# A change to a kernel

A Trainium2 kernel in Tile. Each change is traced through the code before it is run; then its result is given, and at the end why.

## The inputs

The reference program's inputs, by name, type and shape:

~~~text
L0_attn_x: float32 [4, 512, 128]
L0_attn_wq: float32 [128, 128]
L0_attn_wk: float32 [128, 128]
L0_attn_wv: float32 [128, 128]
L0_attn_wgq: float32 [128, 64]
L0_attn_wgk: float32 [128, 64]
L0_attn_wgv: float32 [128, 64]
L0_attn_r_out_w: float32 [64, 128]
L0_attn_gate_local_w: float32 [16, 8]
L0_attn_gate_remote_w: float32 [16, 8]
L0_attn_w_out: float32 [128, 128]
L0_ffn_w_gate: float32 [352, 128]
L0_ffn_w_up: float32 [352, 128]
L0_ffn_w_down: float32 [128, 352]
L1_attn_w_q: float32 [128, 1024]
L1_attn_w_k: float32 [128, 1024]
L1_attn_w_v: float32 [128, 1024]
L1_attn_w_u: float32 [1024, 128]
L1_attn_b_u: float32 [128]
L1_ffn_w1_w: float32 [512, 128]
L1_ffn_w1_s: float32 [512]
L1_ffn_w2_w: float32 [512, 128]
L1_ffn_w2_s: float32 [512]
L1_ffn_h1_w: float32 [512, 512]
L1_ffn_h1_s: float32 [512]
L1_ffn_h2_w: float32 [512, 512]
L1_ffn_h2_s: float32 [512]
L1_ffn_w3_w: float32 [128, 512]
L1_ffn_w3_s: float32 [128]
L2_attn_Wqkv: float32 [128, 384]
L2_attn_Wproj: float32 [128, 128]
L2_attn_lambda_q1: float32 [64]
L2_attn_lambda_k1: float32 [64]
L2_attn_lambda_q2: float32 [64]
L2_attn_lambda_k2: float32 [64]
L2_ffn_Wqkv: float32 [6, 128, 3072]
L2_ffn_q_scale: float32 [6, 64]
L2_ffn_k_scale: float32 [6, 64]
L2_ffn_Wo: float32 [6, 1024, 128]
L2_ffn_ln_g: float32 [6, 128]
L2_ffn_ln_b: float32 [6, 128]
L2_ffn_W1: float32 [6, 128, 682]
L2_ffn_b1: float32 [6, 682]
L2_ffn_W2: float32 [6, 341, 128]
L2_ffn_b2: float32 [6, 128]
L3_attn_A: float32 [128, 16, 16]
L3_attn_Bp: float32 [128, 16]
L3_attn_Cp: float32 [128, 16]
L3_attn_Dp: float32 [128]
L3_attn_Wg: float32 [128, 128]
L3_attn_bg: float32 [128]
L3_attn_gamma: float32 [128]
L3_attn_beta: float32 [128]
L3_ffn_wqkv: float32 [2, 128, 1536]
L3_ffn_q_scale: float32 [2, 64]
L3_ffn_k_scale: float32 [2, 64]
L3_ffn_wo: float32 [2, 512, 128]
L3_ffn_ln_g: float32 [2, 128]
L3_ffn_ln_b: float32 [2, 128]
L3_ffn_w1: float32 [2, 128, 682]
L3_ffn_b1: float32 [2, 682]
L3_ffn_w2: float32 [2, 341, 128]
L3_ffn_b2: float32 [2, 128]
~~~

## The kernel

This version passes the check below. Parts that the changes do not touch are left out, as marked.

~~~python
import math
from contextlib import ExitStack
import numpy as np
import concourse.bass as bass
import concourse.tile as tile
from concourse import mybir
F32 = mybir.dt.float32
BF16 = mybir.dt.bfloat16
AF = mybir.ActivationFunctionType
ALU = mybir.AluOpType
AX = mybir.AxisListType
PSUM = bass.MemoryType.PSUM
DRAM = bass.MemoryType.DRAM
B, S, D = 4, 512, 128
NTOK = B * S
NT = S // 128
# ... lines 17 to 20 left out
HID = 341
HID_TILES = ((0, 128), (128, 128), (256, 85))
L2F = dict(depth=6, heads=16, window=32)
L3F = dict(depth=2, heads=8, window=64)
NCOLS = 13
class Net:
    def __init__(self, tc, ctx, a, out):
        self.tc, self.nc, self.a, self.out = tc, tc.nc, a, out
        self.ctx, nc = ctx, self.nc
        self.pool = lambda name, bufs=1, **kw: tc.tile_pool(name=name, bufs=bufs, **kw)
# ... lines 31 to 36 left out
        self.mean = core[:, 128:256]
        self.flip = core[:, 256:384]
        self.row = core[0:4, 384:896].rearrange("k (q p) -> k q p", q=4)
        self.eps = self.keep.tile([128, 1], F32, name="eps")
        nc.vector.memset(self.eps, 1e-5)
        self.xn = self.keep.tile([128, NTOK], F32, name="xn")
        self.turn = 0
    def stream(self, src, s=None):
        stack = ExitStack()
        pool = stack.enter_context(self.pool("stream"))
        self.xT = pool.tile([128, NTOK], F32, name="xT")
        self.sT = pool.tile([128, NTOK], F32, name="sT")
        for b in range(B):
            self.nc.sync.dma_start(self.tok(self.xT, b), self.tok(src, b))
            if s is not None:
                self.nc.scalar.dma_start(self.tok(self.sT, b), self.tok(s, b))
        return stack
    def scratch(self):
        stack = ExitStack()
# ... lines 56 to 64 stand in the diff
        return hb
    @staticmethod
    def tok(t, b):
        return t[:, b * S : (b + 1) * S]
    def load(self, pool, src, shape=None, name=None, tag="", queue=None):
        t = pool.tile(list(shape or src.shape), F32, name=name, tag=tag or name)
        (queue or self.nc.sync).dma_start(t, src)
        return t
    def copy(self, out, in_):
        self.turn ^= 1
        if self.turn:
            self.nc.vector.tensor_copy(out, in_)
        else:
            self.nc.scalar.copy(out, in_)
    def S2(self):
        return self.psS.tile([128, 2, 512], F32, name="S", tag="S")
    def T(self):
        return self.psT.tile([128, 4, 128], F32, name="T", tag="T")
    def M(self):
        return self.psM.tile([128, 512], F32, name="M", tag="M")
    def mm(self, out, lhsT, rhs, start=True, stop=True):
        self.nc.tensor.matmul(out, lhsT, rhs, start=start, stop=stop)
# ... lines 87 to 89 left out
    def layernorm(self, dst, src, gamma=None, beta=None):
        nc = self.nc
        m = self.M()
        self.mm(m, self.mean, src)
        xc = self.tmp.tile([128, S], F32, name="ln_xc", tag="ln_xc")
        nc.vector.tensor_tensor(xc, src, m, ALU.subtract)
        sq = self.tmp.tile([128, S], F32, name="sq", tag="sq")
        nc.scalar.activation(sq, xc, AF.Square)
        v = self.T().rearrange("p a b -> p (a b)")
        for q in range(NT):
            self.mm(v[:, q : q + 1], sq[:, q * 128 : (q + 1) * 128], self.mean[:, 0:1])
        sd = self.small.tile([128, NT], F32, name="ln_sd", tag="ln_sd")
        nc.scalar.activation(sd, v[:, 0:NT], AF.Sqrt, bias=self.eps)
        rstd = self.small.tile([128, NT], F32, name="ln_r", tag="ln_r")
        nc.vector.reciprocal(rstd, sd)
        t = self.T()
        self.transpose(t[0:NT, 0, :], rstd)
        rows = self.small.tile([NT, 128], F32, name="ln_rows", tag="ln_rows")
        nc.vector.tensor_copy(rows, t[0:NT, 0, :])
        bc = self.M()
        for q in range(NT):
            self.mm(bc[:, q * 128 : (q + 1) * 128], self.row[:, q, :], rows)
        if gamma is None:
            nc.vector.tensor_tensor(dst, xc, bc, ALU.mult)
        else:
            nc.vector.scalar_tensor_tensor(xc, xc, gamma, bc, ALU.mult, ALU.mult)
            nc.gpsimd.tensor_scalar(dst, xc, beta, None, ALU.add)
    def norm_x(self):
        for b in range(B):
            self.layernorm(self.tok(self.xn, b), self.tok(self.xT, b))
    def combine(self, b, f, scale=1.0, last=False):
        nc = self.nc
        g = self.tmp.tile([128, S], F32, name="gate", tag="rot")
        nc.scalar.activation(g, f, AF.Silu, scale=scale)
# ... lines 124 to 135 left out
    def local_latent_attention(self):
        nc, a, tok = self.nc, self.a, self.tok
        scale = 1.0 / math.sqrt(8.0)
        with self.pool("l0c") as C, self.pool("l0w", 2) as W:
# ... lines 140 to 149 left out
            k0 = self.load(C, a["k_l0"], name="k_l0", queue=nc.scalar)
# ... lines 151 to 164 left out
            for b in range(B):
# ... lines 166 to 178 left out
                V = W.tile([128, NT, 128], F32, name="l0_V")
# ... lines 180 to 218 left out
                for q in range(NT):
# ... lines 220 to 226 left out
                    P = W.tile([128, 16, 160], F32, name="l0_P")
# ... lines 228 to 252 left out
                    for g in range(4):
                        PT = W.tile([128, 5, 128], F32, name="l0_PT")
# ... lines 255 to 290 left out
                    PT = W.tile([128, 4, 128], F32, name="l0_PLT")
# ... lines 292 to 402 left out
    def causal_attention(self):
        nc, a, tok = self.nc, self.a, self.tok
        scale = 1.0 / 64.0
        tiles = (((0, 3, 0),), ((1, 3, 0),), ((0, 2, 0), (0, 0, 384)), ((1, 2, 0), (1, 0, 384)), ((0, 1, 0), (1, 1, 256)))
        with self.pool("l1c") as C, self.pool("l1w", 2) as W, self.pool("l1p", 4) as PP, \
                self.pool("l1ps", 3, space=PSUM) as PS, self.pool("l1po", 2, space=PSUM) as PO:
            S2 = lambda: PS.tile([128, 2, 512], F32, name="S", tag="S")
# ... lines 410 to 415 left out
            def values(b):
                V = W.tile([128, NT, 1024], F32, name="l1_V")
                for t in range(NT):
                    p = S2()
                    for n in range(2):
                        self.mm(
                            p[:, n, :], tok(self.xn, b)[:, t * 128 : (t + 1) * 128], w[:, 2048 + 512 * n : 2560 + 512 * n]
                        )
                    self.copy(V[:, t, :], p.rearrange("p a b -> p (a b)"))
                return V
# ... lines 426 to 434 left out
            def softmax(QK, tile_):
# ... lines 436 to 441 left out
                P = PP.tile([128, 2, S], F32, name="l1_P")
# ... lines 443 to 471 left out
            def turn(P, PT, tile_):
                t = S2()
                tv = t.rearrange("p e (i q) -> p e i q", q=128)
                for i in range(4):
                    for e in range(2):
                        self.transpose(tv[:, e, i, :], P[:, e, 128 * i : 128 * i + 128])
                for u, q, c in tile_:
                    self.copy(PT[u][:, :, 0 : q + 1, 128 * q : 128 * q + 128], tv[:, :, c // 128 : c // 128 + q + 1, :])
            def weigh(PT, V, OT, hp):
                o = PO.tile([128, S], F32, name="o", tag="o")
                for k in range(NT):
                    for e in range(2):
                        h = 2 * hp + e
                        nc.tensor.matmul(
                            o[64 * e : 64 * e + 64, 128 * k :], V[:, k, 64 * h : 64 * h + 64], PT[:, e, k, 128 * k :],
                            start=k == 0, stop=True, skip_group_check=k > 0,
                        )
                self.copy(OT[:, hp, :], o)
            def finish(b, OT):
# ... lines 491 to 494 left out
            units = [(b, g, i) for b in range(B) for g in range(4) for i in range(5)]
            rows, quads, made = {}, {}, {}
# ... lines 497 to 501 left out
            for i in range(len(units) + 2):
# ... lines 503 to 507 left out
                if i >= 2:
                    b, g, t = units[i - 2]
                    if t == 0:
                        PT = [PP.tile([128, 2, NT, S], F32, name="l1_PT", bufs=3) for _ in range(2)]
                    turn(made.pop(i - 2), PT, tiles[t])
                    if t == 4:
                        for u in range(2):
                            weigh(PT[u], *rows[b], 2 * g + u)
                        if g == 3:
                            finish(b, rows[b][1])
    def ternary_ffn(self):
        nc, a = self.nc, self.a
        with self.pool("f1c") as C, self.pool("f1w", 2) as W:
            w1 = self.load(C, a["l1_w1T"], name="f1_w1")
            w2 = self.load(C, a["l1_w2T"], name="f1_w2")
# ... lines 523 to 526 left out
            for b in range(B):
                xb = self.tok(self.xn, b)
                h = W.tile([128, 4, S], F32, name="f1_ha")
                for t in range(4):
                    p = self.S2()
                    self.mm(p[:, 0, :], w1[:, t * 128 : (t + 1) * 128], xb)
                    self.mm(p[:, 1, :], w2[:, t * 128 : (t + 1) * 128], xb)
                    z = W.tile([128, S], F32, name="f1_z")
                    nc.scalar.activation(z, p[:, 0, :], AF.Silu, scale=sc[:, t : t + 1])
                    nc.vector.scalar_tensor_tensor(h[:, t, :], p[:, 1, :], sc[:, 4 + t : 5 + t], z, ALU.mult, ALU.mult)
                for i, w in enumerate((h1, h2)):
                    g = W.tile([128, 4, S], F32, name=f"f1_h{i}")
                    for t in range(4):
                        p = self.M()
# ... lines 541 to 543 left out
                        nc.scalar.activation(g[:, t, :], p, AF.Gelu, scale=sc[:, c : c + 1])
                    h = g
                p = self.M()
                for k in range(4):
                    self.mm(p, w3[:, k, :], h[:, k, :], k == 0, k == 3)
                self.combine(b, p, scale=sc[:, 16:17])
    def diff_attention(self):
        with ExitStack() as stack:
            pool = lambda name, bufs=1, **kw: stack.enter_context(self.pool(name, bufs, **kw))
            d = _DiffAttention(
                self, pool("l2c"), pool("l2w", 2), pool("l2p", 3), pool("l2ps", 3, space=PSUM), pool("l2po", 2, space=PSUM),
                pool("l2d", 2, space=DRAM),
            )
            for i in range(5):
                run = []
                if i < 4:
                    run.append((d.maxima(i), 28))
                if i:
                    run.append((d.outputs(i - 1), 28))
                merge(run)
            d.project()
# ... lines 565 to 581 stand in the diff
            cols = self.load(C, a["l3_cols"], name="l3_cols")
            blk = self.load(C, a["k_blk8"], name="l3_blk", queue=nc.scalar)
            wg = self.load(C, a["l3_WgT"], name="l3_wg")
            hpad = DR.tile([128, 640], F32, name="l3_hpad")
            with self.pool("l3h") as H, self.pool("l3a", 2) as A:
                p1 = A.tile([128, 16, 128], F32, name="l3_pow")
                nc.gpsimd.memset(p1, 0.0)
                av = a["L3_attn_A"].rearrange("(g e) n m -> e n g m", e=8)
# ... lines 590 to 593 left out
                p1T = A.tile([128, 16, 128], F32, name="l3_powT")
                for g in range(0, 16, 4):
# ... lines 596 to 598 left out
                    self.copy(p1T[:, g : g + 4, :], t)
# ... lines 600 to 602 left out
                while True:
                    per = min(16, 512 // m)
                    for g0 in range(0, 16, per):
                        p = self.M()
                        for j in range(per):
                            self.mm(p[:, j * m : (j + 1) * m], p1[:, g0 + j, :], W[:, g0 + j, 0:m])
                        self.copy(W[:, g0 : g0 + per, m : 2 * m], p[:, 0 : per * m].rearrange("p (g u) -> p g u", u=m))
# ... lines 610 to 612 left out
                    p2 = A.tile([128, 16, 128], F32, name="l3_pow")
                    p2T = A.tile([128, 16, 128], F32, name="l3_powT") if 2 * m < S else None
                    for g0 in range(0, 16, 4):
                        for dst, l, r in ((p2, p1T, p1), (p2T, p1, p1T)):
                            if dst is None:
                                continue
# ... lines 619 to 621 left out
                            self.copy(dst[:, g0 : g0 + 4, :], t)
# ... lines 623 to 625 left out
                nc.vector.tensor_tensor(
                    cm[:, :, 0:8], blk.unsqueeze(1).to_broadcast([128, 16, 8]),
                    bc[:, 1, :].unsqueeze(2).to_broadcast([128, 16, 8]), ALU.mult,
                )
                cm = cm.rearrange("p g c -> p (g c)")
                p = self.M()
# ... lines 632 to 636 left out
                nc.vector.tensor_scalar(h[:, 127:128], p[:, 0:1], cols[:, 0:1], 1.0, ALU.add, ALU.add)
                nc.sync.dma_start(hpad, h)
            with self.pool("l3w", 2) as W, self.pool("l3t", 3) as TP:
# ... lines 640 to 657 left out
                ys = C.tile([128, 16, 128], F32, name="l3_ys")
# ... lines 659 to 681 left out
    def run(self):
        with self.stream(self.a["xT"]):
            with self.scratch():
                self.norm_x()
                self.local_latent_attention()
                self.fp4_swiglu()
                self.norm_x()
            self.causal_attention()
            with self.scratch():
                self.ternary_ffn()
                self.norm_x()
            self.diff_attention()
            dram = self.ctx.enter_context(self.pool("dram", space=DRAM))
            away = [dram.tile([128, NTOK], F32, name=n) for n in ("away_x", "away_s")]
            for t, d in zip((self.xT, self.sT), away):
                self.nc.sync.dma_start(d, t)
        self.transformer("l2", consts="k_l2", **L2F)
        with self.stream(*away):
            with self.scratch():
                for b in range(B):
                    self.combine(b, self.tok(self.xn, b))
                self.norm_x()
                self.recurrence()
            self.transformer("l3", consts="k_l3", **L3F)
            with self.scratch():
                for b in range(B):
                    self.combine(b, self.tok(self.xn, b), last=True)
def merge(run):
    run, totals = [g for g, _ in run], [t for _, t in run]
    done = [0.0] * len(run)
    while run:
        i = min(range(len(run)), key=lambda k: done[k])
        try:
            done[i] += next(run[i]) / totals[i]
        except StopIteration:
            del run[i], done[i], totals[i]
class _DiffAttention:
    BANKS = (((0, 0, 0),), ((1, 0, 0),), ((0, 1, 0), (0, 3, 384)), ((1, 1, 0), (1, 3, 384)), ((0, 2, 0), (1, 2, 256)))
    def __init__(self, net, C, W, PP, PS, PO, DR):
        self.net, self.nc, self.W, self.PP, self.PS, self.PO, self.DR = net, net.nc, W, PP, PS, PO, DR
# ... lines 722 to 749 left out
        self.made = {}
    def S2(self):
        return self.PS.tile([128, 2, 512], F32, name="S", tag="S")
    def mask(self, out):
        self.nc.tensor.matmul(out, self.identb, self.later, start=False, stop=True, skip_group_check=True)
    def maxima(self, quarter):
        net, nc, W = self.net, self.nc, self.W
# ... lines 757 to 780 left out
        V = W.tile([128, 8, 128], F32, name="l2_V")
# ... lines 782 to 823 left out
        self.made[quarter] = QT, KT, V
        yield 1
    def outputs(self, quarter):
        net, nc = self.net, self.nc
        QT, KT, V = self.made.pop(quarter)
        scale = 1.0 / math.sqrt(8.0)
        def values(m, bank, P):
            for e, i, c in bank:
                n = 128 * (4 - i)
                for b in range(B):
                    x = 32 * (2 * (b % 2) + e)
                    nc.tensor.matmul(
                        o[b // 2][x : x + 32, S - n : S], V[:, 4 * (m // 2) + i, 32 * b : 32 * b + 32],
                        P[b // 2][:, b % 2, c : c + n], start=i == 0, stop=True, skip_group_check=i > 0,
                    )
        for m in range(4):
            g = m // 2
            o = [self.PO.tile([128, S], F32, name="o", tag="o") for _ in range(2)]
            ready = None
            for bank in self.BANKS:
# ... lines 844 to 852 left out
                P = []
                for u in range(2):
                    P.append(self.PP.tile([128, 2, S], F32, name="l2_P", bufs=6))
                    nc.scalar.activation(P[u], s[u], AF.Exp, scale=scale)
                    for _, _, c in bank:
                        d = P[u][:, :, c : c + 128]
# ... lines 859 to 861 left out
                yield 1
                if ready:
                    values(m, *ready)
                ready = bank, P
            values(m, *ready)
            yield 1
            t = self.S2()
            for u in range(2):
                os = self.W.tile([128, S], F32, name="l2_os")
                net.copy(os, o[u])
                for q in range(NT):
                    net.transpose(t[:, u, 128 * q : 128 * q + 128], os[:, 128 * q : 128 * q + 128])
            tv = t.rearrange("p u (x d) -> p (u x) d", d=32)
            r = self.W.tile([128, 32], F32, name="l2_r")
            nc.vector.reciprocal(r, tv[:, :, 8])
            second = r.rearrange("p (x e) -> p x e", e=2)[:, :, 1]
            nc.vector.tensor_scalar(second, second, self.neg_lam, None, ALU.mult)
            pr = self.W.tile([128, 32, 8], F32, name="l2_pr")
            nc.vector.tensor_tensor(pr, tv[:, :, 0:8], r.unsqueeze(2).to_broadcast([128, 32, 8]), ALU.mult)
            pv = pr.rearrange("p (u q b e) d -> p u q b e d", u=2, q=NT, b=2)
            f = 32 * quarter + 8 * m
            for u in range(2):
                nc.gpsimd.tensor_tensor(
                    self.att[:, 2 * u : 2 * u + 2, :, f : f + 8].rearrange("p b q d -> p q b d"),
                    pv[:, u, :, :, 0, :], pv[:, u, :, :, 1, :], ALU.add,
                )
            yield 1
    def project(self):
        net, nc = self.net, self.nc
        sT = net.sT.rearrange("p (b c q) -> p b c q", b=B, q=NT)
        for b in range(B):
            t = self.S2()
# ... lines 894 to 900 left out
            nc.vector.tensor_copy(y, t[:, 1, :])
            p = self.PO.tile([128, S], F32, name="o", tag="o")
            net.mm(p, self.wp, y)
            net.copy(sT[:, b].rearrange("p c q -> p q c"), p.rearrange("p (q c) -> p q c", q=NT))
class _Transformer:
    def __init__(self, net, pre, heads, window, pools, consts):
        self.net, self.nc, self.a, self.pre = net, net.nc, net.a, pre
        self.heads, self.W, self.inner = heads, window, heads * 64
# ... lines 909 to 915 stand in the diff
        self.cols = net.load(C, a[pre + "cols"], name=pre + "_cols")
        k = net.load(C, a[consts][:, 0:288], name=pre + "_k", queue=nc.scalar)
        self.sel, self.spread, self.cen = k[:, 0:32], k[:, 32:160], k[:, 160:288]
        n = NT // self.T
        self.mask = C.tile([128, n, 512], BF16, name=pre + "_mask")
        nc.gpsimd.dma_start(self.mask, a[consts][:, 288 : 288 + 512 * n].rearrange("p (t n) -> p t n", t=n))
        self.identb = C.tile([128, 128], BF16, name=pre + "_identb")
        nc.vector.tensor_copy(self.identb, net.ident)
        self.ve = [C.tile([128, self.NU, 1024 // self.NB], F32, name=f"{pre}_ve{i}") for i in range(2)]
        for i in range(2 if self.split else 1):
# ... lines 926 to 932 stand in the diff
    def first(self):
# ... lines 934 to 939 stand in the diff
        return self.cols[:, l * NCOLS + i : l * NCOLS + i + 1]
    def part(self, kind, l, gp):
        key = kind, l, gp
        if key not in self.weights:
            nc, a, pre = self.nc, self.a, self.pre
            if kind == "qk":
                t = self.WT.tile([128, 1024], F32, name=pre + "_wqk", bufs=2)
                nc.sync.dma_start(t, a[pre + "Wqkv"][l][:, 1024 * gp : 1024 * (gp + 1)])
            elif kind == "v":
                t = self.WT.tile([128, 512], F32, name=pre + "_wv", bufs=2)
                c = 2 * self.inner + 512 * gp
                nc.sync.dma_start(t, a[pre + "Wqkv"][l][:, c : c + 512])
            else:
                t = self.WT.tile([128, 4, 128], F32, name=pre + "_wo", bufs=2)
                nc.sync.dma_start(t, a[pre + "Wo"][l][512 * gp : 512 * (gp + 1)].rearrange("(t p) n -> p t n", p=128))
            self.weights[key] = t
        return self.weights[key]
    def tables(self, l, i):
        if ("tab", l, i) not in self.weights:
            nc, pre = self.nc, self.pre
            tab = self.TB.tile([128, 2, 2, S], F32, name=pre + "_tab")
            nc.scalar.dma_start(tab, self.a["k_rot_" + pre][:, 4 * i : 4 * i + 4, :].rearrange("p (m h) s -> p m h s", m=2))
            for h in range(2):
                v = tab[:, :, h, :]
                nc.vector.tensor_scalar(v, v, self.col(l, 9 + 2 * i + h), None, ALU.mult)
            self.weights["tab", l, i] = tab
        return self.weights["tab", l, i]
    def ff_weights(self, l):
        if ("ff", l) not in self.weights:
            nc, a, pre, WT = self.nc, self.a, self.pre, self.WT
            w1 = WT.tile([128, 2 * HID], F32, name=pre + "_w1", bufs=1)
            nc.sync.dma_start(w1, a[pre + "W1"][l])
            w2 = WT.tile([128, 3, 128], F32, name=pre + "_w2", bufs=1)
            for j, (k0, rows) in enumerate(HID_TILES):
                nc.sync.dma_start(w2[0:rows, j, :], a[pre + "W2"][l, k0 : k0 + rows])
            self.weights["ff", l] = w1, w2
        return self.weights["ff", l]
# ... lines 977 to 1026 stand in the diff
        vo = self.VP.tile([128, n, 1024 // self.NB], F32, name=self.pre + "_vo")
        step = 1024 // (1024 // self.NB)
        for u0 in range(0, n, step):
            p = self.S2()
            pv = p.rearrange("p a (b c) -> p (a b) c", c=1024 // self.NB)
            for u in range(u0, u0 + step):
# ... lines 1033 to 1044 stand in the diff
            nc.sync.dma_start(ve[lo:hi, 1:n, :], vo[lo:hi, 0 : n - 1, :])
            if tp:
                nc.sync.dma_start(ve[lo:hi, 0, :], self.last_vo[lo:hi, n - 1, :])
        self.last_vo = vo
        return vo
    def window(self, c):
        W, odd = self.W, S // 2
# ... lines 1052 to 1060 stand in the diff
        for t in range(T):
            for g in range(2):
                for h in range(2):
                    for bl in range(self.NB):
                        for e in range(2):
                            r = slice(32 * (2 * j + e), 32 * (2 * j + e) + 32)
                            c = self.NB * (T * tp + t) + bl
                            k0, step = self.window(c)
                            kt = qk[gp, g, 1][r, h, :]
                            kw = bass.AP(kt.tensor, kt.offset + k0, [list(kt.ap[0]), [step, 2], [1, W]])
                            net.nc.tensor.matmul(
                                sv[W * bl : W * bl + W, e, t, g, :].rearrange("p (s k) -> p s k", s=2),
                                qk[gp, g, 0][r, h, W * c : W * c + W], kw,
# ... lines 1074 to 1080 stand in the diff
        nc.vector.tensor_reduce(mx, flat, axis=AX.X, op=ALU.max)
        P = self.PP.tile([128, T, 2, 2, 2 * W], F32, name=self.pre + "_P")
        Pv = P.rearrange("p t g e k -> p e (t g) k")
        for e in range(2):
            nc.vector.tensor_tensor(
                Pv[:, e], s[:, e, :].rearrange("p (n k) -> p n k", k=2 * W),
                mx[:, e * n // 2 : (e + 1) * n // 2].unsqueeze(2).to_broadcast([128, n // 2, 2 * W]), ALU.subtract,
            )
        Pf = P.rearrange("p t g e k -> p (t g e k)")
        nc.scalar.activation(Pf, Pf, AF.Exp, scale=8.0)
        rs = net.stat(n, "rs")
# ... lines 1092 to 1127 stand in the diff
                nc.vector.tensor_tensor(
                    On[:, :, e, :], o[:, e, :].rearrange("p (n d) -> p n d", d=64),
                    rv[:, :, e].unsqueeze(2).to_broadcast([128, 2 * T, 64]), ALU.mult,
                )
        else:
            nc.vector.tensor_tensor(
# ... lines 1134 to 1210 stand in the diff
    c = {}
    rows = np.zeros((128, 4, 128), f)
    for q in range(4):
        rows[q, q] = 1.0
    c["k_core"] = np.concatenate(
        [np.eye(128), np.full((128, 128), 1.0 / 128), np.eye(128)[::-1], rows.reshape(128, 512)], 1
    )
    j = np.arange(160)[None]
# ... lines 1219 to 1228 left out
    for name, t in (("l2", L2F), ("l3", L3F)):
        w = t["window"]
        sel = np.zeros((128, 32), f)
        spread = np.zeros((128, 128), f)
        for r in range(4):
            sel[32 * r : 32 * r + 32, r] = 1.0
            spread[r::32, 32 * r : 32 * r + 32] = 1.0
        cen = np.eye(128) - 1.0 / 128
# ... lines 1237 to 1246 left out
        c["k_" + name] = np.concatenate([sel, spread, cen, mask.reshape(128, -1)], 1)
        c["k_rot_" + name] = _rotary(w // 2, w)
    return {k: np.ascontiguousarray(v, dtype=f) for k, v in c.items()}
def _rotary(per_power, window):
# ... lines 1251 to 1257 left out
    scale = base[None].astype(np.float64) ** power[:, None].astype(np.float64)
    cos, sin = np.cos(freqs.astype(np.float64)), np.sin(freqs.astype(np.float64))
    order = t.astype(int).reshape(-1, 2, window).transpose(1, 0, 2).reshape(-1)
    q = [cos * scale, cos * scale, sin * scale, -sin * scale]
    k = [x[order] for x in (cos / scale, cos / scale, sin / scale, -sin / scale)]
# ... lines 1263 to 1284 left out
    for part in v:
# ... lines 1286 to 1306 left out
    for pre, src, names in (
        ("l2", "L2_ffn_", ("Wqkv", "Wo", "W1", "W2")),
        ("l3", "L3_ffn_", ("wqkv", "wo", "w1", "w2")),
    ):
# ... lines 1311 to 1332 left out
~~~

## The check

Each version is built for the chip and then run in the instruction-level simulator with its race detector on. The run must end, and the outputs must be finite and agree with the reference within bounds. A version can fail by a data race, a semaphore race, a deadlock, NaN or inf, wrong values, a read of memory that it has not written, or a refusal by the build. The simulator fills memory that was never written with NaN and refuses most reads of bytes that still belong to an earlier tile. Tile gives a tile its slot at its first write; tiles of one tag take their slots in the order in which the code first writes them, while other ready work may be reordered; a deadlock over slots is found when the kernel is built.

## Change 1, to the kernel above

~~~diff
--- before.py
+++ after.py
@@ -56,9 +56,9 @@
         self.tmp = stack.enter_context(self.pool("tmp", 2))
         self.psS, self.psT, self.psM = (stack.enter_context(self.pool(n, 2, space=PSUM)) for n in ("psS", "psT", "psM"))
         return stack
-    def shifted(self, yb, pool, bufs):
+    def shifted(self, yb, pool, name, bufs):
         nc = self.nc
-        hb = pool.tile([128, S], F32, name="hb", tag="hb", bufs=bufs)
+        hb = pool.tile([128, S], F32, name=name, tag=name, bufs=bufs)
         nc.gpsimd.memset(hb[64:128, 0:1], 0.0)
         nc.vector.tensor_copy(hb[0:64, :], yb[0:64, :])
         nc.vector.tensor_copy(hb[64:128, 1:S], yb[64:128, 0 : S - 1])
@@ -565,17 +565,13 @@
     def transformer(self, pre, depth, heads, window, consts):
         with ExitStack() as stack:
             pool = lambda name, bufs=1, **kw: stack.enter_context(self.pool(pre + name, bufs, **kw))
-            pools = [pool("ps", 3, space=PSUM), pool("pm", 2, space=PSUM), pool("c"), pool("tab", 3), pool("w")]
+            pools = [pool("ps", 2, space=PSUM), pool("pa", 1, space=PSUM), pool("pm", 2, space=PSUM), pool("c"), pool("tab", 3), pool("w")]
             pools += [pool("qk", 12 if heads == 16 else 8), pool("v", 2), pool("p", 2), pool("t", 2)]
             t = _Transformer(self, pre, heads, window, pools, consts)
             t.exp_tables()
             rows = [(l, b) for l in range(depth) for b in range(B)]
-            for i in range(len(rows) + 2):
-                run = []
-                for n, make in enumerate((t.queries_keys, t.attention, t.feed_forward)):
-                    if 0 <= i - n < len(rows):
-                        run.append((make(*rows[i - n]), t.weights_of[n]))
-                merge(run)
+            with self.tc.manual_schedule(engines={mybir.EngineType.PE}):
+                t.run(rows)
     def recurrence(self):
         nc, a = self.nc, self.a
         with self.pool("l3c") as C, self.pool("l3d", 1, space=DRAM) as DR:
@@ -909,7 +905,7 @@
         self.GP = heads // 8
         self.NB = 128 // window
         self.split = self.NB == 4
-        self.PS, self.PM, C, self.TB, self.WT, self.QK, self.VP, self.PP, self.TP = pools
+        self.PS, self.PA, self.PM, C, self.TB, self.WT, self.QK, self.VP, self.PP, self.TP = pools
         nc, a = self.nc, self.a
         self.T = 4 if self.split else 2
         self.NU = self.T * 64 // window
@@ -926,7 +922,7 @@
             for lo, hi in self.second():
                 nc.gpsimd.memset(self.ve[i][lo:hi, 0, :], 0.0)
         self.made, self.weights = {}, {}
-        self.weights_of = (10.0 * self.GP, 25.2 * self.GP if self.split else 25.0, 9.4)
+        self.ready = self.done = self.fed = 0
         self.y = net.xn
     def second(self):
         return ((32, 64), (96, 128)) if self.split else ((64, 128),)
@@ -934,6 +930,8 @@
         return ((0, 32), (64, 96)) if self.split else ((0, 64),)
     def S2(self):
         return self.PS.tile([128, 2, 512], F32, name="S", tag="S")
+    def A2(self):
+        return self.PA.tile([128, 2, 512], F32, name="A", tag="A")
     def M(self):
         return self.PM.tile([128, 512], F32, name="M", tag="M")
     def col(self, l, i):
@@ -977,50 +975,89 @@
     def exp_tables(self):
         tc = self.net.tc
         tc.keep_in_program_order(self.nc.scalar.preload_act_table_set("natural_log_exp_and_others"))
-    def queries_keys(self, l, b):
+    def run(self, rows):
+        n = len(rows)
+        passes = [self.queries_keys(rows), self.attention(rows), self.feed_forward(rows)]
+        at = [0.0, 1.0, 2.4]
+        held = [True, True, True]
+        while passes:
+            free = [i for i in range(len(passes)) if held[i] is True or held[i]()]
+            i = min(free, key=lambda k: at[k])
+            try:
+                got = next(passes[i])
+            except StopIteration:
+                del passes[i], at[i], held[i]
+                continue
+            held[i] = True
+            if callable(got):
+                held[i] = got
+            else:
+                at[i] += got
+    def queries_keys(self, rows):
         net, nc, W = self.net, self.nc, self.W
-        hb = net.shifted(net.tok(self.y, b), self.TP, 3)
-        hk = hb.rearrange("p (u s k) -> p s u k", s=2, k=W)
-        made = {}
-        self.made[l, b] = hb, made
-        for gp in range(self.GP):
+        piece = 0.86 / (10.2 * self.GP)
+        parts = [(n, l, b, gp) for n, (l, b) in enumerate(rows) for gp in range(self.GP)]
+        finish = None
+        for k, (n, l, b, gp) in enumerate(parts):
+            if gp == 0:
+                yield lambda: self.fed > n - B
+                hb = net.shifted(net.tok(self.y, b), self.TP, "hb", 2)
+                hk = hb.rearrange("p (u s k) -> p s u k", s=2, k=W)
+                self.made[l, b] = hb, {}
+            made = self.made[l, b][1]
+            yield lambda: self.done >= k - 2
             w = self.part("qk", l, gp)
-            n2 = self.M()
             sq = []
-            for i in range(2):
+            for x in range(4):
+                i, g = divmod(x, 2)
                 tab = self.tables(l, i)
-                for g in range(2):
-                    p = self.S2()
-                    for h in range(2):
-                        c = 128 * (4 * g + 2 * i + h)
-                        o = p[:, h, :]
-                        net.mm(o.rearrange("p (s u k) -> p s u k", s=2, k=W) if i else o, w[:, c : c + 128], hk if i else hb)
-                        yield 0.86
-                    sq.append(self.TP.tile([128, 2, S], F32, name="sqp", bufs=4))
-                    nc.scalar.activation(sq[-1], p, AF.Square)
-                    t = self.QK.tile([128, 2, S], F32, name=self.pre + "_qk")
-                    nc.vector.tensor_tensor(t, p, tab[:, 0], ALU.mult)
-                    m = self.TP.tile([128, 2, S], F32, name="rotp", bufs=1)
-                    nc.vector.tensor_tensor(m, p, tab[:, 1], ALU.mult)
-                    nc.gpsimd.tensor_tensor(t, t, m[:, ::-1, :], ALU.add)
-                    made[gp, g, i] = t
-            for h in range(2):
-                for x in range(4):
-                    net.mm(n2[32 * x : 32 * x + 32, :], self.sel, sq[x][:, h, :], h == 0, h == 1)
-                yield 1.0
-            rn = self.TP.tile([128, S], F32, name="rn", bufs=1)
-            nc.vector.tensor_scalar(rn, n2, 1e-24, None, ALU.max)
-            nc.scalar.activation(rn, rn, AF.Ln)
-            nc.scalar.activation(rn, rn, AF.Exp, scale=-0.5)
-            for i in range(2):
                 p = self.S2()
-                for g in range(2):
-                    r = slice(64 * i + 32 * g, 64 * i + 32 * g + 32)
-                    net.mm(p[:, g, :], self.spread[r], rn[r])
-                for g in range(2):
-                    t = made[gp, g, i]
-                    nc.vector.tensor_tensor(t, t, p[:, g, :].unsqueeze(1).to_broadcast([128, 2, S]), ALU.mult)
-                yield 0.6
+                for h in range(2):
+                    c = 128 * (4 * g + 2 * i + h)
+                    o = p[:, h, :]
+                    net.mm(o.rearrange("p (s u k) -> p s u k", s=2, k=W) if i else o, w[:, c : c + 128], hk if i else hb)
+                if finish and x == 0:
+                    next(finish)
+                sq.append(self.TP.tile([128, 2, S], F32, name="sqp", bufs=4))
+                nc.scalar.activation(sq[-1], p, AF.Square)
+                t = self.QK.tile([128, 2, S], F32, name=self.pre + "_qk")
+                nc.vector.tensor_tensor(t, p, tab[:, 0], ALU.mult)
+                m = self.TP.tile([128, 2, S], F32, name="rotp", bufs=1)
+                nc.vector.tensor_tensor(m, p, tab[:, 1], ALU.mult)
+                nc.gpsimd.tensor_tensor(t, t, m[:, ::-1, :], ALU.add)
+                made[gp, g, i] = t
+                yield (4 if finish and x == 0 else 2) * piece
+                if finish and x > 0:
+                    next(finish, None)
+                    yield 0.6 * piece
+            finish = self.norms(sq, [made[gp, g, i] for i in range(2) for g in range(2)])
+        yield 0.0
+        for _ in finish:
+            yield 0.0
+    def norms(self, sq, tiles):
+        net, nc = self.net, self.nc
+        n2 = self.M()
+        for h in range(2):
+            for x in range(4):
+                net.mm(n2[32 * x : 32 * x + 32, :], self.sel, sq[x][:, h, :], h == 0, h == 1)
+        rn = self.TP.tile([128, S], F32, name="rn", bufs=1)
+        nc.vector.tensor_scalar(rn, n2, 1e-24, None, ALU.max)
+        nc.scalar.activation(rn, rn, AF.Ln)
+        nc.scalar.activation(rn, rn, AF.Exp, scale=-0.5)
+        yield
+        yield
+        for i in range(2):
+            p = self.S2()
+            for g in range(2):
+                r = slice(64 * i + 32 * g, 64 * i + 32 * g + 32)
+                net.mm(p[:, g, :], self.spread[r], rn[r])
+            for g in range(2):
+                t = tiles[2 * i + g]
+                nc.vector.tensor_tensor(t, t, p[:, g, :].unsqueeze(1).to_broadcast([128, 2, S]), ALU.mult)
+            if i == 0:
+                yield
+        self.ready += 1
+        yield
     def values(self, w, hb, tp, ve):
         net, nc = self.net, self.nc
         n = self.NU
@@ -1033,12 +1070,11 @@
                 if self.split:
                     for e in range(2):
                         net.mm(pv[64 * e : 64 * e + 64, u - u0, :], hb[:, 64 * u : 64 * u + 64], w[:, 256 * e : 256 * e + 256])
-                    yield 0.45
                 else:
                     c = 128 * (n * tp + u)
                     net.mm(pv[:, u - u0, :], hb[:, c : c + 128], w)
-                    yield 0.86
             nc.scalar.copy(vo[:, u0 : u0 + step, :], pv)
+            yield 1.72
         for lo, hi in self.first():
             nc.sync.dma_start(ve[lo:hi], vo[lo:hi])
         for lo, hi in self.second():
@@ -1052,9 +1088,10 @@
         if c % 2:
             return c // 2 * W, odd
         return (c // 2 * W, odd - W) if c else (0, odd)
-    def scores(self, qk, gp, tp, j):
+    def scores(self, u):
         net, nc, W, T = self.net, self.nc, self.W, self.T
-        s = self.S2()
+        qk, gp, tp, j = u["qk"], u["gp"], u["tp"], u["j"]
+        s = self.A2()
         for e in range(2):
             net.mm(s[:, e, :], self.identb, self.mask[:, tp, :])
         sv = s.rearrange("p e (t g k) -> p e t g k", t=T, g=2)
@@ -1074,7 +1111,7 @@
                                 start=False, stop=True, skip_group_check=True,
                                 tile_position=(r.start, W * bl),
                             )
-                yield 0.62
+                yield
         n = 4 * T
         flat = s.rearrange("p e (n k) -> p (e n) k", k=2 * W)
         mx = net.stat(n, "mx")
@@ -1092,36 +1129,38 @@
         nc.vector.tensor_reduce(rs, P.rearrange("p t g e k -> p (t g e) k"), axis=AX.X, op=ALU.add)
         r = net.stat(n, "r")
         nc.vector.reciprocal(r, rs)
-        return P, r
-    def weighted(self, P, r, vo, ve, tp, j, OT):
-        net, nc, W, T = self.net, self.nc, self.W, self.T
+        u["P"], u["r"] = P, r
+    def turn(self, u):
+        net, P = self.net, u["P"]
         t = self.S2().rearrange("p a (b q) -> p (a b) q", q=128)
         Pc = P.rearrange("p t g e k -> p (t g) (e k)") if self.split else P.rearrange("p t g e k -> p (t g e) k")
         for i in range(8):
             net.transpose(t[:, i, :], Pc[:, i, :])
-        PT = self.PP.tile([128, 8, 128], F32, name=self.pre + "_PT")
-        nc.scalar.copy(PT, t)
-        yield 0.9
+        u["PT"] = self.PP.tile([128, 8, 128], F32, name=self.pre + "_PT")
+        self.nc.scalar.copy(u["PT"], t)
+    def weigh(self, u):
+        net, nc, W, T = self.net, self.nc, self.W, self.T
+        tp, j, r, PT, vo, ve = (u[k] for k in ("tp", "j", "r", "PT", "vo", "ve"))
         On = self.PP.tile([128, 2 * T, 2, 64], F32, name=self.pre + "_On", bufs=1)
-        o = self.S2() if self.split else self.M()
+        o = self.A2() if self.split else self.M()
         for i in range(2 * T):
             g = i % 2
             for bl in range(self.NB):
                 c = self.NB * (T * tp + i // 2) + bl
-                v, u = (vo if c % 2 else ve), c // 2 - tp * self.NU
+                v, w = (vo if c % 2 else ve), c // 2 - tp * self.NU
                 for e in range(2):
                     if self.split:
                         rows, d = slice(64 * e, 64 * e + 64), 64 * (2 * g + j)
                         net.mm(
                             o[W * bl : W * bl + W, e, 64 * i : 64 * i + 64], PT[rows, i, W * bl : W * bl + W],
-                            v[rows, u, d : d + 64],
+                            v[rows, w, d : d + 64],
                         )
                     else:
                         n, d = 2 * i + e, 64 * (4 * g + 2 * j + e)
                         net.mm(
-                            o[W * bl : W * bl + W, 64 * n : 64 * n + 64], PT[:, n, W * bl : W * bl + W], v[:, u, d : d + 64]
+                            o[W * bl : W * bl + W, 64 * n : 64 * n + 64], PT[:, n, W * bl : W * bl + W], v[:, w, d : d + 64]
                         )
-            yield 0.3 if self.split else 0.15
+            yield
         rv = r.rearrange("p (n e) -> p n e", e=2)
         if self.split:
             for e in range(2):
@@ -1134,77 +1173,131 @@
                 On.rearrange("p n e d -> p (n e) d"), o.rearrange("p (n d) -> p n d", d=64),
                 r.unsqueeze(2).to_broadcast([128, 4 * T, 64]), ALU.mult,
             )
+        u["On"] = On
+    def turn_back(self, u, OT):
+        net, T, On = self.net, self.T, u["On"]
         t = (self.S2() if self.split else self.M().unsqueeze(1)).rearrange("p a (b q) -> p (a b) q", q=128)
         for i in range(2 * T):
             net.transpose(t[:, i, :], On[:, i].rearrange("p e d -> p (e d)"))
         ov = OT.rearrange("p (g j) (t q) -> p j g t q", j=2, t=T)
         tv = t.rearrange("p (t g) q -> p g t q", g=2)
         for g in range(2):
-            nc.scalar.copy(ov[:, j, g], tv[:, g])
-        yield 0.9 if self.split else 0.45
-    def attention(self, l, b):
+            self.nc.scalar.copy(ov[:, u["j"], g], tv[:, g])
+    def output(self, u, OT):
+        net, T, tp = self.net, self.T, u["tp"]
+        wo = self.part("o", u["l"], u["gp"])
+        p = self.M()[:, 0 : 128 * T]
+        for t in range(4):
+            net.mm(p, wo[:, t, :], OT[:, t, :], t == 0, t == 3)
+        ys = net.tok(self.y, u["b"])[:, 128 * T * tp : 128 * T * (tp + 1)]
+        self.nc.vector.tensor_tensor(ys, ys, p, ALU.add)
+    def attention(self, rows):
+        n = NT // self.T
+        units = [
+            dict(l=l, b=b, gp=gp, tp=tp, j=j)
+            for l, b in rows for gp in range(self.GP) for tp in range(n) for j in range(2)
+        ]
+        of_row = len(units) // len(rows)
+        of_part = of_row // self.GP
+        piece = 1.0 / (of_row * (12.6 if self.split else 6.3))
+        step, many = (0.62, 2 * self.T)
+        for i in range(len(units) + 2):
+            u = units[i] if i < len(units) else None
+            last = units[i - 1] if 0 < i <= len(units) else None
+            older = units[i - 2] if i > 1 else None
+            if u:
+                if i % of_row == 0:
+                    yield lambda: (u["l"], u["b"]) in self.made
+                    hb, qk = self.made.pop((u["l"], u["b"]))
+                u["qk"] = qk
+                yield lambda: self.ready > i // of_part
+                work = self.scores(u)
+                for k in range(many // 2):
+                    next(work)
+                    yield step * piece
+            if last:
+                self.turn(last)
+                yield 0.9 * piece
+            if u:
+                for _ in work:
+                    yield step * piece
+            if older:
+                if older["j"] == 0:
+                    OT = self.TP.tile([128, 4, 128 * self.T], F32, name=self.pre + "_OT", bufs=1)
+                self.turn_back(older, OT)
+                yield 0.9 * piece
+            if last:
+                for _ in self.weigh(last):
+                    yield (0.3 if self.split else 0.15) * piece
+            if u:
+                if u["j"] == 0:
+                    u["ve"] = self.ve[u["gp"] if self.split else u["tp"]]
+                    v = self.values(self.part("v", u["l"], u["gp"]), hb, u["tp"], u["ve"])
+                    u["vo"] = yield from scaled(v, piece)
+                else:
+                    u["ve"], u["vo"] = last["ve"], last["vo"]
+            if older and older["j"] == 1:
+                self.output(older, OT)
+                yield (3.44 if self.split else 1.72) * piece
+                older.clear()
+            if older is not None and (i - 1) % of_part == 0:
+                self.done += 1
+    def feed_forward(self, rows):
         net, nc = self.net, self.nc
-        hb, qk = self.made.pop((l, b))
-        yb = net.tok(self.y, b)
-        n = NT // self.T
-        units = [(gp, tp, j) for gp in range(self.GP) for tp in range(n) for j in range(2)]
-        ready = {}
-        for i in range(len(units) + 1):
-            if i < len(units):
-                gp, tp, j = units[i]
-                P = yield from self.scores(qk, gp, tp, j)
-                if j == 0:
-                    ve = self.ve[gp if self.split else tp]
-                    vo = yield from self.values(self.part("v", l, gp), hb, tp, ve)
-                    OT = self.TP.tile([128, 4, 128 * self.T], F32, name=self.pre + "_OT", bufs=1)
-                ready[i] = (*P, vo, ve, tp, j, OT)
-            if i:
-                yield from self.weighted(*ready[i - 1])
-                gp, tp, j = units[i - 1]
+        piece = 0.86 / 9.5
+        for n, (l, b) in enumerate(rows):
+            yield lambda: self.done >= (n + 1) * self.GP
+            w1, w2 = self.ff_weights(l)
+            yb = net.tok(self.y, b)
+            hb = net.shifted(yb, self.TP, "hf", 1)
+            p = self.M()
+            net.mm(p, self.cen, hb)
+            sq = self.TP.tile([128, S], F32, name="ffs", bufs=1)
+            nc.scalar.activation(sq, p, AF.Square)
+            nc.vector.tensor_copy(hb, p)
+            yield piece
+            p = self.M()
+            net.mm(p, net.mean, sq)
+            nc.scalar.activation(sq, p, AF.Ln, bias=net.eps)
+            nc.scalar.activation(sq, sq, AF.Exp, scale=-0.5)
+            nc.vector.tensor_tensor(hb, hb, sq, ALU.mult)
+            nc.vector.tensor_scalar(hb, hb, self.col(l, 0), self.col(l, 1), ALU.mult, ALU.add)
+            yield piece
+            u = [self.TP.tile([128, S], F32, name="ffu", bufs=3) for _ in HID_TILES]
+            for j in range(3):
+                p = self.S2()
+                for x in range(2):
+                    k, gate = (2 * j + x) % 3, 2 * j + x < 3
+                    k0, r = HID_TILES[k]
+                    c = k0 + (HID if gate else 0)
+                    net.mm(p[0:r, x, :], w1[:, c : c + r], hb)
+                    if gate:
+                        nc.scalar.activation(u[k][0:r], p[0:r, x, :], AF.Identity, bias=self.col(l, 5 + k)[0:r])
                 if j == 1:
-                    o = ready[i - 1][-1]
-                    wo = self.part("o", l, gp)
-                    p = self.M()[:, 0 : 128 * self.T]
-                    for t in range(4):
-                        net.mm(p, wo[:, t, :], o[:, t, :], t == 0, t == 3)
-                        yield 0.86 if self.split else 0.43
-                    ys = yb[:, 128 * self.T * tp : 128 * self.T * (tp + 1)]
-                    nc.vector.tensor_tensor(ys, ys, p, ALU.add)
-    def feed_forward(self, l, b):
-        net, nc = self.net, self.nc
-        w1, w2 = self.ff_weights(l)
-        yb = net.tok(self.y, b)
-        hb = net.shifted(yb, self.TP, 3)
-        p = self.S2()
-        net.mm(p[:, 0, :], self.cen, hb)
-        sq = self.TP.tile([128, S], F32, name="ffg", bufs=1)
-        nc.scalar.activation(sq, p[:, 0, :], AF.Square)
-        yield 0.86
-        net.mm(p[:, 1, :], net.mean, sq)
-        rstd = self.TP.tile([128, S], F32, name="ffu", bufs=3)
-        nc.scalar.activation(rstd, p[:, 1, :], AF.Ln, bias=net.eps)
-        nc.scalar.activation(rstd, rstd, AF.Exp, scale=-0.5)
-        nc.vector.tensor_tensor(hb, p[:, 0, :], rstd, ALU.mult)
-        nc.vector.tensor_scalar(hb, hb, self.col(l, 0), self.col(l, 1), ALU.mult, ALU.add)
-        yield 0.86
-        u = []
-        for j, (k0, rows) in enumerate(HID_TILES):
-            p = self.S2()
-            net.mm(p[0:rows, 0, :], w1[:, k0 : k0 + rows], hb)
-            net.mm(p[0:rows, 1, :], w1[:, HID + k0 : HID + k0 + rows], hb)
-            g = self.TP.tile([128, S], F32, name="ffg", bufs=1)
-            nc.scalar.activation(g[0:rows], p[0:rows, 1, :], AF.Gelu, bias=self.col(l, 5 + j)[0:rows])
-            u.append(self.TP.tile([128, S], F32, name="ffu", bufs=3))
-            nc.vector.scalar_tensor_tensor(
-                u[j][0:rows], p[0:rows, 0, :], self.col(l, 2 + j)[0:rows], g[0:rows], ALU.add, ALU.mult
-            )
-        self.exp_tables()
-        yield 5.2
-        p = self.M()
-        for j, (k0, rows) in enumerate(HID_TILES):
-            net.mm(p, w2[0:rows, j, :], u[j][0:rows], j == 0, j == 2)
-        nc.vector.scalar_tensor_tensor(yb, p, self.col(l, 8), yb, ALU.add, ALU.add)
-        yield 2.6
+                    for k, (_, r) in enumerate(HID_TILES):
+                        nc.scalar.activation(u[k][0:r], u[k][0:r], AF.Gelu)
+                    self.exp_tables()
+                for x in range(2):
+                    k = 2 * j + x - 3
+                    if k >= 0:
+                        r = HID_TILES[k][1]
+                        nc.vector.scalar_tensor_tensor(
+                            u[k][0:r], p[0:r, x, :], self.col(l, 2 + k)[0:r], u[k][0:r], ALU.add, ALU.mult
+                        )
+                yield 2 * piece
+            p = self.M()
+            for j, (k0, r) in enumerate(HID_TILES):
+                net.mm(p, w2[0:r, j, :], u[j][0:r], j == 0, j == 2)
+            nc.vector.scalar_tensor_tensor(yb, p, self.col(l, 8), yb, ALU.add, ALU.add)
+            self.fed = n + 1
+            yield 3 * piece
+def scaled(pieces, by):
+    while True:
+        try:
+            weight = next(pieces)
+        except StopIteration as stop:
+            return stop.value
+        yield weight * by
 def _constants():
     f = np.float32
     p = np.arange(128)[:, None]
~~~

### Trace

1. Hunks in order.
 - `shifted` takes a tag name, so there are now tags `hb` and `hf`.
 - `transformer`: PSUM pools become `ps` 2, new `pa` 1 and `pm` 2; PE is put under `manual_schedule`, and `t.run(rows)` replaces `merge`.
 - `__init__` gains `PA` and the counters `ready`, `done` and `fed`; `A2` is added.
 - `run` interleaves three passes by the smallest `at`, with held conditions.
 - `queries_keys` and `norms`: tag `hb` goes from 3 buffers to 2; the norms are spread over the next part.
 - `values`: only the yields change.
 - `scores` moves to tag `A`; `turn`, `weigh`, `turn_back` and `output` are split apart.
 - `attention` becomes a three-deep pipeline over all units.
 - `feed_forward` uses tags `hf` 1, `ffs` 1 and `ffu` 3; Gelu is batched. `scaled` is added.

2. PSUM. `ps` is 2 tiles of two banks, `pa` one tile of two, `pm` two of one: 4 + 2 + 2 = 8 banks. The Trainium skill gives 8 banks of 2 KiB per partition, so it fits exactly. SBUF: `hb` loses one 2 KiB tile, `hf` adds one, and `ffs` replaces `ffg`. The sum does not grow.

3. New operands. `Identity` reads PSUM on ScalarE into `u[k][0:r]`, and Gelu then works in place on the same rows. `scalar_tensor_tensor` has one PSUM tensor input and one SBUF input. In the j=1 step the gate of k=2 is written at x=0 (index 2), ahead of the three Gelus. All three `u` are therefore written before they are read, and the operands are legal.

4. Tag `A`, one slot. Within iteration i, `scores(u)` runs to its end, subtraction included, before `weigh(last)` asks for `A2()`. The release needs only DVE work on already traced matmuls, so PE order closes this one.

5. The ordering that now matters is PE program order: `manual_schedule(engines={PE})` keeps matmuls as written, while slots are still taken at first write. Any matmul whose input tile waits for a slot that only a later matmul frees will never start. Among the held conditions that order the passes are `self.fed > n - B`, `self.done >= k - 2` and `self.ready > i // of_part`. Each tag of `queries_keys` needs a check against them.

6. `done`: `(i - 1) % of_part == 0` with `older = units[i - 2]`. At i = of_part·m + 1 the older unit is the last of part m−1, so done = m means parts 0..m−1 are finished. `done >= k - 2` therefore covers parts up to k−3 only.

7. l2: GP = 2, tag `hb` with 2 buffers. Row n starts at k = 2n; done ≥ 2n−2 finishes parts up to 2n−3, which is all of row n−2. The slot of row n is thus free of later PE readers, and the guard closes l2. Tag `l2_qk` has 12 slots, three parts of four tiles; part k reuses part k−3, also finished.

8. l3: heads = 8, so GP = 1 and k = n. Row n takes the `hb` slot of row n−2, but done ≥ n−2 finishes only rows up to n−3. Question: can the first matmul of row n precede the last `values` of row n−2? window = 64 gives NB = 2, T = 2 and two `tp`, so four units per row. The second `values` of row r reads `hb[:, c : c + 128]` at unit i = 4r + 2. Only `at` can keep the order, so it has to be computed.

9. `at` of `queries_keys`: piece q = 0.86/10.2 = 0.08431. Row 0 yields 4·2 = 8 pieces; each later row yields 4 + 3·2.6 = 11.8. Before row n: Q = q(8 + 11.8(n−1)). Q2 = 1.669, Q3 = 2.664, Q4 = 3.659, Q5 = 4.654, Q6 = 5.649.

10. `at` of `attention`: piece p = 1/(4·6.3) = 0.03968, starting at 1.0. i=0 yields 4·0.62 + 1.72 = 4.2; i=1 yields 2.48 + 0.9 + 0.6 = 3.98; each later iteration yields 2.48 + 0.9 + 0.9 + 0.6 + 1.72 = 6.6. The `values` of an even iteration come after 4.88 pieces of it. For row n−2 the point is:
 - n=2, i=2: 1.518, below Q2.
 - n=3, i=6: 2.566, below Q3.
 - n=4, i=10: 3.613, below Q4.
 - n=5, i=14: 1 + p(8.18 + 12·6.6 + 4.88) = 4.661, above Q5 = 4.654.
 - n=6, i=18: 5.709, above Q6 = 5.649.
 So from row 5 on, the query pass is the smaller one and is picked first.

11. Could a held condition postpone row 5? `fed > 1`: feed-forward row 1 sets fed = 2 when its `at` is about 4.12, and done ≥ 2 came at attention 3.42, so it holds. `done >= 3`: set at the end of i=13, attention `at` 4.467, so it holds. `ready`: part 3 becomes ready in the x=3 step of row 4, which leaves `at[0]` at Q5; attention then runs row 3 only until it passes 4.654. Feed-forward at 4.39 may go first but changes neither of the two. No guard delays row 5.

12. The order written on PE is therefore: row 5's first `net.mm(..., hb)` before row 3's `values` for tp=1. Row 5's `hb` is the third live tile of a tag with 2 slots, beside rows 3 and 4. Its first write, `memset` in `shifted`, waits for row 3's `hb` to be released; that release waits for the i=14 `values` matmul; that matmul stands behind row 5's matmul on PE, which needs the new `hb`. This is a closed cycle.

13. Tag `l3_qk`, 8 slots: row n reuses row n−2 here also. At n=2 the x=0 matmul lands between the halves of unit 3's scores. The pending `S` tile holds one of two slots, the scores use `A`, and the next x follows 4 pieces later, after those scores. This one drains.

14. Weighing: the PSUM, Gelu and l2 checks close. The l3 `hb` cycle is fixed by program order and not by timing; rows 5, 6 and 7 all meet it, and row 6 by a clear margin of 0.06. It would be found as slots are allotted during the build, ahead of any numeric result. The forecast is a deadlock over the `hb` slots.

Verdict before the run: it deadlocks (chance of passing: 8 in 100).

### Result

The version deadlocked.

~~~text
DeadlockException: Deadlock detected!
Tile l3_w1_44151 (needed by I-44152, InstDMACopy from kernel.py::969) is waiting for a slot of tag 'l3_w1' (without tag= or offset=, a tile's tag is its name) of pool 'l3w' (bufs=1); all of that tag's slots are held by l3_w1_42286.
Tile l3_w2_44153 (needed by I-44154, InstDMACopy from kernel.py::972) is waiting for a slot of tag 'l3_w2' (without tag= or offset=, a tile's tag is its name) of pool 'l3w' (bufs=1); all of that tag's slots are held by l3_w2_42288.
Tile hb_43316 (needed by I-43317, InstMemset from kernel.py::62) is waiting for a slot of tag 'hb' (without tag= or offset=, a tile's tag is its name) of pool 'l3t' (bufs=2); all of that tag's slots are held by hb_42406, hb_42850.
Tile hf_43683 (needed by I-43684, InstMemset from kernel.py::62) is waiting for a slot of tag 'hf' (without tag= or offset=, a tile's tag is its name) of pool 'l3t' (bufs=1); all of that tag's slots are held by hf_43215.
If the tiles on a line above must be live at the same time, raise bufs= for their tag or give some of them another tag.
  line 1422, in kernel: with tile.TileContext(nc) as tc, ExitStack() as ctx:
~~~

## Trying a fix

Step 12 found this: `hb_43316` is the third `hb` where pool `l3t` has bufs=2, held by `hb_42406` and `hb_42850`; the `hf`, `l3_w1` and `l3_w2` lines look like followers. Step 6's guard needs three rows of slots; step 13's `l3_qk` has two as well.

~~~diff
--- before.py
+++ after.py
@@ -567,5 +567,5 @@
             pool = lambda name, bufs=1, **kw: stack.enter_context(self.pool(pre + name, bufs, **kw))
             pools = [pool("ps", 2, space=PSUM), pool("pa", 1, space=PSUM), pool("pm", 2, space=PSUM), pool("c"), pool("tab", 3), pool("w")]
-            pools += [pool("qk", 12 if heads == 16 else 8), pool("v", 2), pool("p", 2), pool("t", 2)]
+            pools += [pool("qk", 12), pool("v", 2), pool("p", 2), pool("t", 2)]
             t = _Transformer(self, pre, heads, window, pools, consts)
             t.exp_tables()
@@ -1002,5 +1002,5 @@
             if gp == 0:
                 yield lambda: self.fed > n - B
-                hb = net.shifted(net.tok(self.y, b), self.TP, "hb", 2)
+                hb = net.shifted(net.tok(self.y, b), self.TP, "hb", 2 if self.split else 3)
                 hk = hb.rearrange("p (u s k) -> p s u k", s=2, k=W)
                 self.made[l, b] = hb, {}
~~~

Row n of l3 now reuses row n-3 in both tags, which `self.done >= k - 2` covers whatever `at` says. The risk is SBUF: 18 KiB more in l3, beside 16 KiB of stream tiles and 1 KiB of extra mask. Against l2, the `ve`, `vo`, `On` and `OT` tiles save 22 KiB and the old eight `qk` slots saved 16, so l3 should stay about 3 KiB below l2, which fits. A hidden second fault remains possible. Chance of passing: 82 in 100.

The patched version passed the check.

The run confirms that the build and the simulator accept three l3 `hb` slots and twelve `l3_qk` slots, and that SBUF holds them; it does not test the `qk` hunk alone or the 3 KiB estimate, and the patched version was not run on a chip. It cures the fault, keeping the interleaving and PE order. It gives up the cut to two `hb` slots in l3, and 18 KiB there. The guard in `queries_keys` was another place to mend it.

## Why change 1 failed

With PE order fixed, a matmul that waits for a slot must come after every matmul on which the release of the slot's old tile depends. The code, the check's text on slots and the message give this rule.

Before the change no `manual_schedule` fixed PE's order, `hb` had three slots, and the loop over `merge(run)` ended one row's attention before it began the queries two rows later.

On a chip. The build stops while the instructions are being ordered, so no program exists and nothing reaches a chip.

The trace in hindsight. The trace's forecast was right. Steps 8 to 12 decided it, and their sums agree when recounted: 11.8 pieces a row for the queries, 6.6 an iteration for attention. Step 5 takes it as given that PE order stays as written; the results are consistent with this. Step 13's drain of `l3_qk` was worked for n=2 alone. The failing run did not name that tag, and the patched version gives it a third row of slots, so neither of these two runs settles whether eight slots would have drained with `hb` mended. The trace did not mention the waits on `hf`, `l3_w1` and `l3_w2`. The patched version passed without touching them, which fits waits that followed from the first one.

To carry over. When a change fixes one engine's order and paces passes by weights and guards, check for each tag and each configuration that the guard finishes the last reader of the slot being reused. Where only the weights keep that order, sum them over every row, since a small drift can reverse it several rows in.
